# A change to a kernel

A Trainium2 kernel in raw Bass. Each change is traced through the code before it is run; then its result is given, and at the end why.

## The inputs

From the reference program:

~~~python
kernel_name = 'mk_sandwich_d2_jaxref_r8_893c63'
~~~

The reference program's inputs, by name, type and shape:

~~~text
L0_attn_x: float32 [4, 512, 256]
L0_attn_A_log: float32 [256, 16]
L0_attn_D: float32 [256]
L0_attn_W_xproj: float32 [96, 256]
L0_attn_W_dt: float32 [256, 64]
L0_attn_b_dt: float32 [256]
L0_ffn_gamma: float32 [256]
L0_ffn_beta: float32 [256]
L0_ffn_weight: float32 [256, 256]
L0_ffn_bias: float32 [256]
L0_ffn_alpha: float32 [256]
L1_attn_W_delta: float32 [256, 128]
L1_attn_W_dt: float32 [128, 256]
L1_attn_b_dt: float32 [256]
L1_attn_W_B: float32 [256, 16]
L1_attn_W_C: float32 [256, 16]
L1_attn_A_log: float32 [256, 16]
L1_attn_D: float32 [256]
L1_ffn_gate_w: float32 [16, 256]
L1_ffn_w1: float32 [16, 176, 256]
L1_ffn_w2: float32 [16, 256, 176]
L1_ffn_w3: float32 [16, 176, 256]
L1_ffn_sw1: float32 [352, 256]
L1_ffn_sw2: float32 [256, 352]
L1_ffn_sw3: float32 [352, 256]
~~~

## The kernel

This version passes the check below. Parts that the changes do not touch are left out, as marked.

~~~python
import concourse.bass as bass
from concourse import mybir
from contextlib import ExitStack
F32 = mybir.dt.float32
BF16 = mybir.dt.bfloat16
U32 = mybir.dt.uint32
ALU = mybir.AluOpType
ACT = mybir.ActivationFunctionType
AX = mybir.AxisListType
P = 128
D = 256
H = D // P
BATCH, SEQ = 4, 512
T = BATCH * SEQ
C = T // P
CQ = 4
Q = C // CQ
N = 16
# ... lines 19 to 24 left out
EPS = 1e-5
STEPS = BATCH * N
STATE_RING, ABAR_RING, CREP_RING, V_RING, B_RING = 4, 4, 4, 4, 2
PAIR = 2 * N
# ... lines 29 to 36 left out
def sandwich_kernel(nc, x, eye, a_log, d_skip, w_in, w_dt, b_dt, gamma, beta, weight, bias, alpha,
                    gate_wt, upper, counts, w13, w2, w2s, row_id, c_rows, x_sorted, y_tok, out):
    ctx = ExitStack()
    with ctx:
        def sb(name, shape, dt=F32):
            return ctx.enter_context(nc.sbuf_tensor(name, shape, dt))
        def sem(name):
            return ctx.enter_context(nc.semaphore(name))
        X = sb("residual", [P, C, D])
        tok_a = sb("tok_a", [P, C, D])
        feat_a = sb("feat_a", [P, H, T])
        arena = sb("arena", [P, 3 * H * T // 1])
        dtT = arena[:, 0:H * T].rearrange("p (h t) -> p h t", h=H)
# ... lines 50 to 58 left out
        bcT = rings[0:2 * N, ring_end:ring_end + T]
        v_ring = rings[:, ring_end:ring_end + V_RING * CQ * D].rearrange("p (r c d) -> p r c d", r=V_RING, c=CQ)
        dtpT = rings[:, ring_end + T:ring_end + 2 * T]
        bc_rows = [dtpT[RANK[0]:RANK[0] + 2 * N, :], bcT]
# ... lines 63 to 69 left out
        b_tok = sb("b_tok", [P, C, N])
        ident_bf = sb("ident_bf", [P, P], BF16)
        a_sb = [sb(f"a_sb{l}", [P, H, N]) for l in range(2)]
        dskip_sb = [sb(f"dskip_sb{l}", [P, H]) for l in range(2)]
        win_sb = [sb(f"win_sb{l}", [P, H, RANK[l] + 2 * N]) for l in range(2)]
        wdt_sb = [sb(f"wdt_sb{l}", [RANK[l], D]) for l in range(2)]
        bdt_sb = [sb(f"bdt_sb{l}", [P, H]) for l in range(2)]
        gamma_sb, beta_sb, bias_sb, alpha_sb = (sb(f"{n}_sb", [P, H]) for n in ("gamma", "beta", "bias", "alpha"))
# ... lines 78 to 126 left out
        y_k = [tok_a, w13_sb[:, 0].rearrange("p e i -> p (e i)")[:, 0:C * D].rearrange("p (c d) -> p c d", c=C)]
        st6 = sb("st6", [P, C, 6])
        mom, mom_y, mom_r = (sb(n, [P, C, 2]) for n in ("mom", "mom_y", "mom_r"))
        std = sb("std", [P, C])
        rstd, shift = sb("rstd", [P, C]), sb("shift", [P, C])
        std_y, std_r, rstd_y, rstd_r, minus_rstd = (sb(n, [P, C]) for n in ("std_y", "std_r", "rstd_y", "rstd_r", "minus_rstd"))
# ... lines 133 to 150 left out
        both = [ctx.enter_context(nc.psum_tensor(f"both{i}", [P, H * SEQ], F32)) for i in range(B_RING)]
        bank = [both[i // H][:, i % H * SEQ:(i % H + 1) * SEQ] for i in range(H * B_RING)]
# ... lines 153 to 166 left out
        var_ready, std_ready = sem("var_ready"), sem("std_ready")
        scale_ready = sem("scale_ready")
        norm_ready = sem("norm_ready")
        tr_ready, tr_copied = sem("tr_ready"), sem("tr_copied")
        d_ready = sem("d_ready")
# ... lines 172 to 178 stand in the diff
        pre_ready, pre_used = sem("pre_ready"), sem("pre_used")
        exp_ready, w_ready, err_ready, ln_ready = (
            sem(n) for n in ("exp_ready", "w_ready", "err_ready", "ln_ready"))
        dt_ready, u_ready, u0_ready, edge_ready = sem("dt_ready"), sem("u_ready"), sem("u0_ready"), sem("edge_ready")
        half_scanned, half_ready = sem("half_scanned"), sem("half_ready")
        a_exp_ready, a_ready = sem("a_exp_ready"), sem("a_ready")
        bc_copied, btok_ready, btok_copied = sem("bc_copied"), sem("btok_ready"), sem("btok_copied")
# ... lines 186 to 207 left out
                             "tgT_copied", "ty_ready", "ty_copied"))
        y_loaded = [[sem(f"y_loaded{k}{q}") for q in range(Q)] for k in range(2)]
        rows_added = sem("rows_added")
        weights_ready, mix_ready, mixed = sem("weights_ready"), sem("mix_ready"), sem("mixed")
# ... lines 212 to 223 stand in the diff
        combine = [("gates", 1), ("gates", 2), ("m_add", 0), ("m_stat", 0), ("m_norm", 0), ("m_stat", 1), ("m_norm", 1),
                   ("m_out", 0), ("m_stat", 2), ("m_norm", 2), ("m_out", 1), ("m_stat", 3), ("m_norm", 3),
                   ("m_stat", 4), ("m_norm", 4), ("m_out", 2), ("m_out", 3), ("m_out", 4)]
        mix_part = [slice(0, CQ), slice(CQ, 2 * CQ), slice(2 * CQ, 3 * CQ), slice(3 * CQ, 3 * CQ + 2), slice(3 * CQ + 2, C)]
# ... lines 228 to 231 left out
        def norm_of(name):
            return {"y_add": (tok_a, tok_a, y_normed), "f_norm": (tok_a, X, g_normed),
                    "x_norm": (tok_a, X, x_normed), "m_norm": (f_moe, f_moe, m_normed)}[name]
        def f_out(c):
            return f_bank[c // CQ % 2][c % CQ // 2][:, c % 2 * D:(c % 2 + 1) * D]
        def moments(name, l):
            return ((mom_y, std_y, rstd_y) if name[0] == "y" and l == 1 else (mom_r, std_r, rstd_r) if name[0] == "r" else
                    (mom, std, rstd))
        block = ctx.enter_context(nc.Block())
        @block.sync
        def _(sp):
            def load_x(q):
                g = slice(q * CQ, (q + 1) * CQ)
                sp.dma_start(X[:, g, :], x.rearrange("(c p) d -> p c d", p=P)[:, g, :]).then_inc(ld_x[q], 16)
            def load_ssm(l):
                sp.dma_start(win_sb[l][:, :, :], w_in[l].rearrange("(h p) r -> p h r", p=P)).then_inc(ld_win[l], 16)
                sp.dma_start(wdt_sb[l][:, :], w_dt[l]).then_inc(ld_dt[l], 16)
                sp.dma_start(bdt_sb[l][:, :], b_dt[l]).then_inc(ld_dt[l], 16)
# ... lines 250 to 256 left out
            for dst, src in ((gamma_sb, gamma), (beta_sb, beta), (bias_sb, bias), (alpha_sb, alpha)):
# ... lines 258 to 267 left out
            def store_c(l):
                for q in range(Q):
                    t = slice(q * SEQ, (q + 1) * SEQ)
                    sp.wait_ge(bc_copied if l else proj_copied, q + 1)
                    sp.dma_start(c_rows[l][:, t], bc_rows[l][N:2 * N, t]).then_inc(c_stored[q], 16)
# ... lines 273 to 288 left out
            for s in range(STEPS):
                load_c(1, s)
                if s == 0:
                    sp.wait_ge(dt_ready, 2 * BATCH * H)
# ... lines 293 to 312 left out
            for c in range(0, C, 2):
                sp.wait_ge(out_ready, c // 2 + 1)
                sp.dma_start(out.rearrange("(c p) d -> p c d", p=P)[:, c:c + 2, :], X[:, c:c + 2, :]).then_inc(stored, 16)
            sp.wait_ge(stored, 16 * C // 2)
        @block.vector
        def _(dve):
            steps = [0]
            norms = [0]
            stat_of = {}
            def done(ins, times=1):
                steps[0] += times
                return ins.then_inc(dve_done, 1)
            def settle():
                dve.wait_ge(dve_done, steps[0])
            def stat(src, q, ready=None, count=0, each=1, into=mom):
# ... lines 328 to 332 left out
                settle()
# ... lines 334 to 337 left out
                stat_of[q] = norms[0]
            def x_of(c):
                return X[:, c, :]
            def scale(name, q):
                g = mix_part[q] if name == "m_norm" else slice(q * CQ, (q + 1) * CQ)
                dve.wait_ge(std_ready, stat_of[q])
                done(dve.reciprocal(rstd[:, g], std[:, g]))
                settle()
                if name != "x_norm" or use_act(q):
# ... lines 347 to 355 stand in the diff
                settle()
                done(dve.tensor_tensor(kept[:, :], kept[:, :], shift[:, :], ALU.add))
                settle()
                done(dve.scalar_tensor_tensor(kept[:, :], kept[:, :], -1.0, mean_in[:, :], ALU.mult, ALU.subtract))
            def x_scales(q):
                g = slice(q * CQ, (q + 1) * CQ)
                dve.wait_ge(std_ready, stat_of[q])
                dve.reciprocal(x_scale[:, g], std[:, g]).then_inc(x_scaled, 1)
            def softmax():
                done(dve.tensor_copy(weights, top8[:, :, 0:2]))
                settle()
                done(dve.tensor_tensor(gates[:, :, :], gates[:, :, :], top8[:, :, 0:1].to_broadcast([P, C, E + 2]), ALU.subtract))
                settle()
                dve.tensor_tensor(gates[:, :, :], gates[:, :, :], x_scale[:, :].unsqueeze(2).to_broadcast([P, C, E + 2]), ALU.mult)\
                   .then_inc(sm_in, 1)
            def softmax_sums():
                dve.wait_ge(sm_out, 1)
                done(dve.tensor_reduce(row[:, :], gates[:, :, 0:E], AX.X, ALU.add))
                settle()
                done(dve.reciprocal(row[:, :], row[:, :]))
                settle()
                dve.tensor_tensor(weights, weights, row[:, :].unsqueeze(2).to_broadcast([P, C, 2]), ALU.mult)\
                   .then_inc(weights_ready, 1)
            def stage(name, q, l):
# ... lines 380 to 382 left out
                if name == "x_stat":
# ... lines 384 to 392 left out
                elif name == "x_norm" and l < 2:
                    if l == 0:
                        dve.wait_ge(std_ready, stat_of[q])
                        done(dve.reciprocal(rstd[:, g], std[:, g]))
                        settle()
                        done(dve.tensor_copy(mean_in[:, g], mom[:, g, 0]))
                    else:
                        scale(name, q)
                        if use_act(q):
                            return
                    for c in range(q * CQ, (q + 1) * CQ):
                        dve.tensor_scalar(tok_a[:, c, :], X[:, c, :], mom[:, c, 0:1], rstd[:, c:c + 1], ALU.subtract,
                                          ALU.mult).then_inc(norm_ready, 1)
                elif name == "b_cols":
# ... lines 407 to 411 left out
                elif name == "err":
# ... lines 413 to 416 left out
                    for h in range(H):
                        i = k * H + h + 1
                        dve.wait_ge(exp_ready, i)
                        dve.tensor_scalar(w_buf[:, h, t], uT[:, h, t], 1.0, None, ALU.add).then_inc(w_ready, 1)
                    for h in range(H):
                        i = k * H + h + 1
# ... lines 423 to 428 stand in the diff
                elif name == "dt":
                    if q == Q - 1:
                        dve.wait_ge(utr_copied, l * Q * 2 + 2)
                        for h in range(H):
                            dve.tensor_scalar(d_diag[:, h, :], ident[:, :], dskip_sb[l][:, h:h + 1], None, ALU.mult)\
                               .then_inc(d_ready, 1)
                    settle()
                    for h in range(H):
                        dve.wait_ge(ln_ready, k * H + h + 1)
                        dve.tensor_tensor(dtT[:, h, t], dtT[:, h, t], w_buf[:, h, t], ALU.add).then_inc(dt_ready, 1)
                    for h in range(H - 1):
                        dve.wait_ge(dt_ready, k * H + h + 1)
                        dve.tensor_tensor(uT[:, h, t], dtT[:, h, t], feat_a[:, h, t], ALU.mult).then_inc(u0_ready, 1)
                elif name == "y_stat":
# ... lines 443 to 445 left out
                elif name == "y_add":
                    if q >= 2:
                        dve.wait_ge(std_ready, stat_of[q])
                        if l == 1:
                            dve.reciprocal(rstd_y[:, g], std_y[:, g]).then_inc(scale_ready, 1)
                        else:
# ... lines 452 to 459 stand in the diff
                    dve.wait_ge(std_ready, stat_of[q])
                    done(dve.reciprocal(rstd_r[:, g], std_r[:, g]))
                    settle()
                    for c in range(q * CQ, (q + 1) * CQ):
                        dve.scalar_tensor_tensor(X[:, c, :], f_out(c), rstd_r[:, c:c + 1], X[:, c, :], ALU.mult, ALU.add)\
                           .then_inc(r_added, 1)
                elif name == "pick":
# ... lines 467 to 473 left out
                    settle()
                    for c in range(q * CQ, (q + n) * CQ):
                        done(dve.max(top8[:, c, :], gates[:, c, 0:E]))
                    settle()
                    for c in range(q * CQ, (q + n) * CQ):
                        done(dve.max_index(top8i[:, c, :], top8[:, c, :], gates[:, c, 0:E]))
                    settle()
                    done(dve.tensor_copy(top2[:, g, :], top8i[:, g, 0:2]))
                    settle()
# ... lines 483 to 487 left out
                    settle()
                    dve.tensor_tensor(picked[:, g, :], onehot[0][:, g, :], onehot[1][:, g, :], ALU.add).then_inc(onehot_ready, 1)
            def ssm_weights(l):
                dve.wait_ge(ld_ssm[l], 32)
                dve.wait_ge(a_exp_ready, l + 1)
                dve.tensor_scalar(a_sb[l][:, :, :], a_sb[l][:, :, :], -1.0, None, ALU.mult).then_inc(a_ready, 1)
            def b_columns(l):
                dve.wait_ge(btok_ready, l + 1)
                dve.tensor_copy(b_tok[:, :, :], bank[0][:, :].rearrange("p (c k) -> p c k", c=C)[:, :, 0:N])\
                   .then_inc(btok_copied, 1)
            def y_stat_part(l, b, j):
                if j < CQ:
                    dve.wait_ge(ysum_free[b], l * 2 + j // 2 + 1)
                    done(dve.bn_stats(st6[:, b * CQ + j, :], tok_a[:, b * CQ + j, :]))
                else:
                    settle()
# ... lines 504 to 507 left out
                    stat_of[b] = norms[0]
            def y_out(l):
                dve.wait_ge(state_free, l * STEPS + PAIR - 1)
                for j in range(2):
                    c = 2 * j
                    dve.tensor_copy(tok_a[:, c:c + 2, :], ysum_of[0][j][:, :].rearrange("p (c d) -> p c d", c=2))\
                       .then_inc(ysum_free[0], 1)
            def scan(l):
                settle()
                base = l * STEPS
                dve.wait_ge(edge_ready, len(abar_pair))
                for s in range(STEPS):
# ... lines 520 to 524 left out
                    if s < STEPS - 1:
                        dve.tensor_tensor_scan(h_s, decay_s.rearrange("p h t -> p (h t)"), both[s % B_RING][:, :],
                                               0.0, ALU.mult, ALU.add).then_inc(h_ready, 1)
                    else:
                        dve.tensor_tensor_scan(h_s[:, 0:SEQ], decay_s[:, 0], bank[s % B_RING * H][:, :],
                                               0.0, ALU.mult, ALU.add).then_inc(half_scanned, 1)
                        dve.tensor_tensor_scan(h_s[:, SEQ:H * SEQ], decay_s[:, 1], bank[s % B_RING * H + 1][:, :],
                                               0.0, ALU.mult, ALU.add).then_inc(h_ready, 1)
                    if s == STEPS - 2:
                        dve.wait_ge(std_ready, stat_of[1])
                        if l == 0:
                            dve.reciprocal(rstd_y[:, 0:2 * CQ], std_y[:, 0:2 * CQ]).then_inc(scale_ready, 2)
# ... lines 537 to 542 left out
            def ffn_weights():
# ... lines 544 to 548 left out
                settle()
                for h in range(H):
                    done(dve.bn_aggr(mom[:, C - H + h, :], st6[:, C - H + h, :]))
                settle()
                for h in range(H):
                    ins = dve.tensor_scalar(fw_sb[:, h, :], fw_sb[:, h, :], mom[:, C - H + h, 0:1], None, ALU.subtract)
                ins.then_inc(fsign_in, 1)
                dve.wait_ge(fsign_in, 2)
                dve.tensor_tensor(scaled_bias[:, :], bias_sb[:, :], alpha_sb[:, :], ALU.mult).then_inc(bias_ready, 1)
            dve.memset(zeros[:, :], 0.0).then_inc(zeros_ready, 1)
            dve.memset(ones[:, :], 1.0)
            dve.memset(eps_sb[:, :], EPS)
            dve.memset(eps2_sb[:, :], EPS * EPS)
# ... lines 562 to 568 stand in the diff
                stage(name, q, 2)
            shared_done = [0]
            def shared_gates(n):
                for i in range(shared_done[0], shared_done[0] + n):
# ... lines 573 to 575 left out
                    dve.scalar_tensor_tensor(gated[:, c % 2, g * INTER:(g + 1) * INTER], bank[g][:, INTER:2 * INTER],
                                             x_scale[:, c:c + 1], silu[:, g, :], ALU.mult, ALU.mult).then_inc(gated_ready, 1)
# ... lines 578 to 581 left out
            done(dve.tensor_tensor_scan(chunk_end.rearrange("p e c -> p (e c)"), not_first, chunk_count, 0.0, ALU.mult, ALU.add))
            settle()
            done(dve.tensor_tensor(more_rows, chunk_end[:, :, C - 1:C].to_broadcast([P, E, E]),
                                   iota_rows.unsqueeze(1).to_broadcast([P, E, E]), ALU.is_gt))
            settle()
            done(dve.tensor_reduce(tiles_e[:, :], more_rows, AX.X, ALU.add))
            done(dve.tensor_tensor(chunk_end, chunk_end, chunk_count.rearrange("p (e c) -> p e c", e=E), ALU.subtract))
            settle()
            done(dve.tensor_tensor_scan(tile_end[:, :], ones[:, 0:E], tiles_e[:, :], 0.0, ALU.mult, ALU.add))
            settle()
            done(dve.tensor_tensor(row0[:, :], tile_end[:, :], tiles_e[:, :], ALU.subtract))
            settle()
            done(dve.scalar_tensor_tensor(chunk_end, row0[:, :].unsqueeze(2).to_broadcast([P, E, C]), float(P), chunk_end,
                                          ALU.mult, ALU.add))
            settle()
            done(dve.tensor_tensor(slot, work[0][:, 0:C * E].rearrange("p (c e) -> p c e", c=C),
                                   chunk_end.rearrange("p e c -> p c e"), ALU.add))
            shared_gates(2)
            settle()
            for k in range(2):
                done(dve.tensor_tensor(slot_k, slot, onehot[k], ALU.mult))
                settle()
                done(dve.tensor_reduce(slot_f[:, k, :], slot_k, AX.X, ALU.add))
                settle()
# ... lines 606 to 608 left out
            settle()
            done(dve.tensor_reduce(tile_ef[:, :], past_end, AX.X, ALU.add))
            settle()
# ... lines 612 to 615 left out
            settle()
            done(dve.tensor_copy(slot_tile[:, :, :], slot_part[:, :, :]))
            settle()
            for k in range(2):
                done(dve.scalar_tensor_tensor(slot_row[:, k, :], slot_tile[:, k, :], -float(P), slot_f[:, k, :], ALU.mult, ALU.add))
            settle()
            for k in range(2):
# ... lines 623 to 629 left out
                settle()
                dve.tensor_tensor(inv_tile[:, k, :, 0:TILES], inv_tile[:, k, :, TILES:],
                                  iota_block[:, k, :].unsqueeze(2).to_broadcast([P, C, TILES]), ALU.mult).then_inc(inverse_in, 1)
                dve.wait_ge(inverse_in, 2 * k + 1)
                dve.tensor_scalar(inv_tile[:, k, :, TILES:], inv_tile[:, k, :, TILES:], row_sb[:, 0:1], None,
                                  ALU.mult).then_inc(inverse_in, 1)
                shared_gates(2)
            def token_rows():
                dve.wait_ge(inverse_ready, 1)
                done(dve.tensor_copy(inv_sb[:, :], work[1][:, TILES:2 * TILES]))
                settle()
                done(dve.scalar_tensor_tensor(inv_sb[:, :], work[1][:, 0:TILES], float(P), inv_sb[:, :], ALU.mult, ALU.add))
                done(dve.scalar_tensor_tensor(spare_sb[:, :], work[1][:, 0:TILES], 0.0, spare_sb[:, :], ALU.is_equal, ALU.mult))
                settle()
                dve.tensor_tensor(dest[:, :], inv_sb[:, :], spare_sb[:, :], ALU.add).then_inc(rows_ready, 1)
            done(dve.tensor_scalar(spare_sb[:, :], iota_tile, float(P), row_sb[:, 0:1], ALU.mult, ALU.add))
# ... lines 646 to 651 left out
            def tile_gate(at, i):
                dve.wait_ge(tsilu_ready, at(i + 1))
                dve.tensor_tensor(gated[:, i % 2, 0:INTER], silu[:, i % 2, :], bank[i % 2][:, INTER:2 * INTER],
                                  ALU.mult).then_inc(tgated_ready, 1)
# ... lines 656 to 671 left out
            def restore(q):
                dve.wait_ge(rows_normed, C)
                for c in range(q * CQ, (q + 1) * CQ):
                    done(dve.tensor_scalar(X[:, c, :], X[:, c, :], mean_in[:, c:c + 1], None, ALU.add))
# ... lines 676 to 678 left out
            for name, q in combine:
                if name == "m_add":
                    dve.wait_ge(moe_copied, (q + 1) * CQ)
                    for k in range(2):
                        dve.wait_ge(y_loaded[k][q], 16)
                        for c in range(q * CQ, (q + 1) * CQ):
                            dve.scalar_tensor_tensor(f_moe[:, c, :], y_k[k][:, c, :], weights[:, c, k:k + 1], f_moe[:, c, :],
                                                           ALU.mult, ALU.add).then_inc(rows_added, 1)
# ... lines 687 to 689 left out
                elif name == "m_stat":
# ... lines 691 to 695 left out
                    settle()
                    for c in range(g.start, g.stop):
                        ins = dve.bn_aggr(mom[:, c, :], st6[:, c, :])
                    ins.then_inc(var_ready, 1)
                    norms[0] += 1
                    stat_of[q] = norms[0]
                elif name == "m_norm":
                    scale(name, q)
                else:
                    for c in range(mix_part[q].start, mix_part[q].stop, 2):
                        dve.wait_ge(m_normed, c + 2)
                        dve.tensor_tensor(X[:, c:c + 2, :], X[:, c:c + 2, :], f_moe[:, c:c + 2, :], ALU.add).then_inc(out_ready, 1)
        @block.scalar
        def _(act):
            roots, norms = [0], [0]
            def root(g, of=(mom, std), twice=False):
                roots[0] += 1
                act.wait_ge(var_ready, roots[0])
                act.activation(of[1][:, g], of[0][:, g, 1], ACT.Sqrt, bias=eps2_sb[:, 0:1] if twice else eps_sb[:, 0:1],
                               scale=1.0 + EPS if twice else 1.0).then_inc(std_ready, 1)
            def normalise(name, q, l):
                norms[0] += 1
# ... lines 718 to 723 stand in the diff
                    act.wait_ge(shift_ready, (q + 1) * CQ)
                dst, src, signal = norm_of(name)
                for c in range(g.start, g.stop):
                    y = last_y(c) if name == "y_add" and q >= 2 else mix(c) if name == "m_norm" and q else src[:, c, :]
                    if name == "y_add" and l == 1:
                        ins = act.activation(dst[:, c, :], y, ACT.Copy, scale=rstd_y[:, c:c + 1])
                    else:
                        ins = act.activation(dst[:, c, :], y, ACT.Identity, scale=rstd[:, c:c + 1], bias=shift[:, c:c + 1])
                    ins.then_inc(signal, 1)
            def row_norm(c):
                act.wait_ge(x_scaled, c // CQ + 1)
                act.activation(tok_a[:, c, :], X[:, c, :], ACT.Copy, scale=x_scale[:, c:c + 1]).then_inc(rows_normed, 1)
            def stage(name, q, l):
# ... lines 737 to 739 left out
                if name in ("x_stat", "y_stat", "f_stat", "r_stat", "m_stat"):
                    root(mix_part[q] if name == "m_stat" else g, moments(name, l)[0:2], name == "f_stat")
                    if (name, q, l) == ("x_stat", Q - 1, 2):
                        act.preload_act_table_set("silu_and_others")
                elif name in ("y_add", "f_norm", "m_norm") or name == "x_norm" and l == 1 and use_act(q):
                    normalise(name, q, l)
                elif name == "f_mm":
                    if q == 0:
                        act.wait_ge(bias_ready, 1)
                    for h in range(H):
                        act.wait_ge(ffn_ready, q * H + h + 1)
                        act.activation(feat_a[:, h, t], bank[4 + h][:, :], ACT.Identity, scale=alpha_sb[:, h:h + 1],
                                       bias=scaled_bias[:, h:h + 1]).then_inc(scaled, 1)
                elif name == "turn":
                    for h in range(H):
                        act.wait_ge(tr_ready, k * H + h + 1)
                        act.activation(feat_a[:, h, t], turn_bank[l][h][:, :], ACT.Copy).then_inc(tr_copied, 1)
                elif name == "proj":
# ... lines 758 to 766 stand in the diff
                            act.wait_ge(ld_ssm[i], 32)
                            act.activation(a_sb[i][:, :, :], a_sb[i][:, :, :], ACT.Exp).then_inc(a_exp_ready, 1)
                        act.wait_ge(fsign_in, 2)
                        act.activation(fw_sign[:, :, :], fw_sb[:, :, :], ACT.Sign).then_inc(fsign_out, 1)
                elif name == "pre":
                    if q == 0:
                        act.preload_act_table_set("natural_log_exp_and_others")
# ... lines 774 to 786 stand in the diff
                elif name == "u_turn":
                    if l == 0 and q == 0:
# ... lines 789 to 795 stand in the diff
                        act.wait_ge(utr_ready, k * 2 + j + 1)
                        act.activation(tok_a[:, q * CQ + 2 * j:q * CQ + 2 * j + 2, :],
                                       u_bank[l][j][:, :].rearrange("p (c d) -> p c d", c=2), ACT.Copy).then_inc(utr_copied, 1)
                    if q == 1:
                        for b in range(Q):
                            act.wait_ge(c_stored[b], 16 * (l + 1))
                        act.wait_ge(btok_copied, l + 1)
                    if q in (1, 2):
# ... lines 804 to 809 stand in the diff
                    for h in range(H):
                        act.wait_ge(ftr_ready, q * H + h + 1)
                        act.activation(a_signT[:, h, t], bank[2 + h][:, :], ACT.Sign, scale=gamma_sb[:, h:h + 1],
                                       bias=beta_sb[:, h:h + 1]).then_inc(ftr_copied, 1)
# ... lines 814 to 816 left out
                elif name == "x_norm" and l == 2:
                    for c in range(q * CQ, (q + 1) * CQ):
                        row_norm(c)
            def decays(l, s):
                b, n = batch_state(s)
                if n == 0:
                    act.wait_ge(a_ready, l + 1)
                    act.wait_ge(dt_ready, (l * BATCH + b + 2) * H)
                if s >= ABAR_RING:
                    act.wait_ge(h_ready, l * STEPS + s + 2 - ABAR_RING)
                for h in range(H):
                    steps_of = dtT[:, h, b * SEQ:(b + 2) * SEQ].rearrange("p (r t) -> p r t", r=2)
                    act.activation(abar_pair[s // 2 % 2][:, :, h, h:], steps_of[:, :, h:], ACT.Exp,
                                   scale=a_sb[l][:, h, n:n + 1]).then_inc(abar_ready, 1)
            def input_part(l, s):
# ... lines 832 to 834 left out
                for j in range(CQ):
                    c = b * CQ + j
                    dst, src = ((v_ring[:, s % V_RING, j, 0:P], ident[:, :]) if j < diagonals(s) else
                                (v_ring[:, s % V_RING, j, :], tok_a[:, c, :]))
                    ins = act.activation(dst, src, ACT.Copy, scale=b_tok[:, c, n:n + 1])
                ins.then_inc(v_ready, 1)
            def scan(l):
                act.wait_ge(utr_copied, (l + 1) * Q * 2)
                for s in range(V_RING, STEPS, 2):
                    input_part(l, s)
                    input_part(l, s + 1)
                    if s == PAIR + SUM_LAG + 1:
                        act.wait_ge(state_free, l * STEPS + PAIR)
                        for j in range(2):
                            c = CQ + 2 * j
                            act.activation(tok_a[:, c:c + 2, :], ysum_of[1][j][:, :].rearrange("p (c d) -> p c d", c=2), ACT.Copy)\
                               .then_inc(ysum_free[1], 1)
                    decays(l, s)
            for name, q in in_turn(into_ssm, range(Q)):
                stage(name, q, 0)
            def first_norms(l):
                act.preload_act_table_set("sqrt_and_others")
                for b in range(2):
                    root(slice(b * CQ, (b + 1) * CQ), moments("y", l)[0:2])
                for b in range(2):
# ... lines 860 to 868 stand in the diff
                if name not in ("y_stat", "y_add") or q >= 2:
                    stage(name, q, 2)
            def mix_weights(first):
# ... lines 872 to 874 left out
                for n in range(first, min(first + 3, 2 * C)):
                    ins = act.activation(mix_diag[n], ident[:, :], ACT.Copy, scale=weights[:, n // 2, n % 2:n % 2 + 1])
                    if n % (2 * CQ) == 2 * CQ - 1:
                        ins.then_inc(mix_ready, 1)
            def shared(lo, hi):
                for c in range(lo, hi + 2):
                    if c < hi:
                        for g in range(2):
                            act.wait_ge(up_ready, 2 * c + g + 1)
                            act.wait_ge(x_scaled, c // CQ + 1)
                            act.activation(silu[:, g, :], bank[g][:, 0:INTER], ACT.Silu, scale=x_scale[:, c:c + 1])\
                               .then_inc(silu_ready, 1)
                    if lo <= c - 1 < hi:
                        k = (c - 1) % 2
                        act.wait_ge(gT_ready, c)
                        act.activation(gatedT[:, k, 0:2, :], bank[2 + k][:, 0:2 * P].rearrange("p (a b) -> p a b", a=2), ACT.Copy)
                        act.activation(gatedT[0:SR, k, 2, :], bank[2 + k][0:SR, 2 * P:3 * P], ACT.Copy).then_inc(gT_copied, 1)
                        if c == C:
                            act.preload_act_table_set("sqrt_and_others")
                    if c - 2 >= lo:
# ... lines 895 to 897 left out
                        act.activation(f_moe[:, c - 2, :], ysum[c % 2][:, 0:D], ACT.Copy).then_inc(moe_copied, 1)
                        if c == SHARED_FIRST - 1:
                            stage("softmax", 0, 2)
# ... lines 901 to 904 left out
            def turned_out(k):
                act.activation(gatedT[:, k, 0, :], bank[2 + k][:, 0:P], ACT.Copy)
                return act.activation(gatedT[0:IR, k, 3, :], bank[2 + k][0:IR, P:2 * P], ACT.Copy)
# ... lines 908 to 920 left out
            for name, q in combine[1:]:
                stage(name, q, 2)
        @block.gpsimd
        def _(pool):
            def product(l):
                for s in range(STEPS):
                    pool.wait_ge(crep_loaded[s % CREP_RING], 16 * (l * STEPS // CREP_RING + s // CREP_RING + 1))
                    if s == STEPS - 1:
                        pool.wait_ge(half_scanned, l + 1)
                        h_first = state[:, s % STATE_RING, 0:SEQ]
                        pool.tensor_tensor(h_first, h_first, crep[:, s % CREP_RING, :], ALU.mult).then_inc(half_ready, 1)
                        pool.wait_ge(h_ready, l * STEPS + s + 1)
                        h_second = state[:, s % STATE_RING, SEQ:H * SEQ]
                        pool.tensor_tensor(h_second, h_second, crep[:, s % CREP_RING, :], ALU.mult).then_inc(hc_ready, 1)
# ... lines 935 to 938 left out
                    pool.tensor_tensor(h_both, h_both, c_row, ALU.mult).then_inc(hc_ready, 1)
            def stage(name, q, l):
                g = slice(q * CQ, (q + 1) * CQ)
                if name == "y_add":
                    for c in range(q * CQ, (q + 1) * CQ):
                        pool.wait_ge(y_normed, (l - 1) * C + c + 1)
                        pool.tensor_tensor(X[:, c, :], X[:, c, :], tok_a[:, c, :], ALU.add).then_inc(y_added, 1)
                elif name == "dt":
                    k = l * Q + q
                    t = slice(q * SEQ, (q + 1) * SEQ)
                    pool.wait_ge(dt_ready, (k + 1) * H)
                    pool.tensor_tensor(uT[:, H - 1, t], dtT[:, H - 1, t], feat_a[:, H - 1, t], ALU.mult).then_inc(u_ready, 1)
            for decay in abar_pair:
                pool.memset(decay[:, :, H - 1, 0:1], 0.0).then_inc(edge_ready, 1)
# ... lines 953 to 959 stand in the diff
                stage(name, q, 2)
            pool.wait_ge(h_ready, 2 * STEPS)
            pool.memset(gatedT[:, :, :, :], 0.0).then_inc(gT_cleared, 1)
            pool.wait_ge(sorted_zeroed, 16 * TILES)
            for k in range(2):
                pool.wait_ge(slots_ready, k + 1)
                for c in range(C):
# ... lines 967 to 969 left out
                    pool.indirect_dma_start(out=x_sorted, out_offset=bass.IndirectOffsetOnAxis(ap=slot_u[k][:, c:c + 1], axis=0),
                                            in_=tok_a[:, c, :], in_offset=None).then_inc(sorted_ready, 16)
# ... lines 972 to 977 left out
        def _(pe):
            idle_turns = {("turn", 0): 16, ("turn", 1): 22, ("gate", 0): 2, ("turn", 2): 6, ("gate", 1): 4, ("turn", 3): 6,
# ... lines 980 to 985 left out
            def stage(name, q, l):
# ... lines 987 to 989 left out
                    stay_busy(idle_turns[name, q], bank[5 if y_two_read[0] else 3])
                if name == "turn":
                    y_two_read[0] = l == 2 and q >= 2
# ... lines 993 to 1001 stand in the diff
                    if l == 1 and q == 0:
                        pe.wait_ge(scaled, Q * H)
                    if l == 2 and q == 0:
# ... lines 1005 to 1012 left out
                elif name == "proj":
# ... lines 1014 to 1020 left out
                    if k > Q:
                        pe.wait_ge(bc_copied, k - Q)
                    pe.wait_ge(tr_copied, (k + 1) * H)
                    for j, (lo, hi) in enumerate([(0, r), (r, r + 2 * N)] if l else [(0, r + 2 * N)]):
# ... lines 1025 to 1027 left out
                        ins.then_inc(proj_ready, 1)
                elif name == "pre":
                    pe.wait_ge(proj_copied, k + 1)
                    if q == 0:
                        pe.wait_ge(ld_dt[l], 32)
                        if l:
# ... lines 1034 to 1039 stand in the diff
                elif name == "b_cols":
                    if q == 1:
                        b_columns(l)
                elif name == "dt" and l == 0 and q == 0:
# ... lines 1044 to 1054 left out
                elif name == "u_turn":
# ... lines 1056 to 1062 left out
                            for h in range(H):
                                ins = pe.transpose(u_bank[l][j][:, (i * H + h) * P:(i * H + h + 1) * P],
                                                   uT[:, h, c * P:(c + 1) * P], ident[:, :])
                        ins.then_inc(utr_ready, 1)
# ... lines 1067 to 1073 stand in the diff
                        for j in range(CQ):
                            ins = pe.transpose(bank[2 + h][:, j * P:(j + 1) * P], tok_a[:, q * CQ + j, h * P:(h + 1) * P],
                                               ident[:, :])
                        ins.then_inc(ftr_ready, 1)
                elif name == "f_mm":
# ... lines 1079 to 1088 left out
                elif name == "f_back":
# ... lines 1090 to 1101 left out
            def scan(l):
                base = l * STEPS
                def inputs(s):
# ... lines 1105 to 1107 left out
                    for h in range(H):
                        for j in range(CQ):
                            o = both[s % B_RING][:, h * SEQ + j * P:h * SEQ + (j + 1) * P]
                            if j < diagonals(s):
                                c = batch_state(s)[0] * CQ + j
                                pe.matmul(o, tok_a[:, c, h * P:(h + 1) * P], v_ring[:, s % V_RING, j, 0:P], start=True, stop=True)
# ... lines 1114 to 1118 left out
                def total(s):
# ... lines 1120 to 1133 left out
                    for h in range(H):
                        if s == STEPS - 1:
                            pe.wait_ge(hc_ready, base + s + 1) if h else pe.wait_ge(half_ready, l + 1)
                        for j in range(CQ):
                            ins = pe.matmul(y_part(b, j, h), state[:, s % STATE_RING, h * SEQ + j * P:h * SEQ + (j + 1) * P],
                                            ident[:, :], start=n == 0 and h == 0 and j % 2 == 0, stop=n == N - 1, is_transpose=True,
                                            skip_group_check=True)
                    ins.then_inc(state_free, 1)
# ... lines 1142 to 1147 stand in the diff
                    if s == 1:
                        stage("u_turn", Q - 1, l)
                    if s >= SUM_LAG:
                        total(s - SUM_LAG)
# ... lines 1152 to 1160 left out
            def b_columns(l):
                pe.wait_ge(bc_copied if l else proj_copied, Q)
                lo = 0 if l else RANK[0]
                for c in range(C):
                    ins = pe.transpose(bank[0][:, c * 2 * N:(c + 1) * 2 * N], bc_rows[l][:, c * P:(c + 1) * P],
                                       ident[lo:lo + 2 * N, lo:lo + 2 * N])
                ins.then_inc(btok_ready, 1)
            pe.wait_ge(ld_ident, 16)
            for name, q in in_turn(into_ssm, range(Q)):
# ... lines 1170 to 1178 stand in the diff
            def up(xT, e, k):
                for h in range(H):
                    ins = pe.matmul(bank[k][:, 0:2 * INTER], xT[h], w13_sb[:, h, e, :], start=h == 0, stop=h == H - 1)
                return ins
            def turn(k):
# ... lines 1184 to 1255 left out
            def tile_step(at, i):
# ... lines 1257 to 1269 left out
                if i >= 0:
                    pe.wait_ge(tgated_ready, at(i + 1))
                    turn(i % 2).then_inc(tgT_ready, 1)
# ... lines 1273 to 1286 left out
            shared(SHARED_FIRST, C)
            pe.wait_ge(moe_copied, C)
            for q in range(Q - 1, len(mix_part)):
                shared_part(q)
# ... lines 1291 to 1297 stand in the diff
    return 2 if 1 <= batch_state(s)[1] <= 2 * CQ else 3
def in_turn(stages, batches=range(Q - 1, -1, -1)):
    for step in range(len(stages) + Q - 1):
        for q in batches:
            if 0 <= step - q < len(stages):
                yield stages[step - q], q
# ... lines 1304 to 1316 left out
def run_tiles(engine, step, begin=-2):
    first = UNROLLED
    rounds = (TILES - 2 - first) // LOADS
    for i in range(begin, first):
        step(Tile(), i)
    with engine.Fori(0, rounds) as m:
        for k in range(LOADS):
            step(Tile(m), first + k)
    for i in range(first + rounds * LOADS, TILES):
        step(Tile(), i)
def kernel(**inputs):
# ... lines 1328 to 1334 left out
    arrays = {
# ... lines 1336 to 1344 left out
        **{n: i[f"L0_ffn_{n}"].reshape(H, P).T for n in ("gamma", "beta", "bias", "alpha")},
# ... lines 1346 to 1358 left out
    ap["c_rows"] = [nc.dram_tensor(f"c_rows{l}", (N, T), F32, kind="Internal").ap() for l in range(2)]
# ... lines 1360 to 1363 left out
    return r.results[0]["out"].reshape(BATCH, SEQ, D)
~~~

## The check

Each version is built for the chip and then run in the instruction-level simulator with its race detector on. The run must end, and the outputs must be finite and agree with the reference within bounds. A version can fail by a data race, a semaphore race, a deadlock, NaN or inf, wrong values, a read of memory that it has not written, or a refusal by the build. The simulator fills memory that was never written with NaN and refuses most reads of bytes that still belong to an earlier tile.

## Change 1, to the kernel above

~~~diff
--- before.py
+++ after.py
@@ -172,7 +172,8 @@
         ftr_ready, ftr_copied = sem("ftr_ready"), sem("ftr_copied")
         y_normed, x_normed, m_normed, y_added, r_added = (
             sem(n) for n in ("y_normed", "x_normed", "m_normed", "y_added", "r_added"))
-        shift_ready, bias_ready = sem("shift_ready"), sem("bias_ready")
+        shift_ready, bias_ready, minus_ready = sem("shift_ready"), sem("bias_ready"), sem("minus_ready")
+        g_first, relu_ready = sem("g_first"), sem("relu_ready")
         g_normed, x_scaled, rows_normed = sem("g_normed"), sem("x_scaled"), sem("rows_normed")
         scaled, ftok_ready = sem("scaled"), sem("ftok_ready")
         proj_ready, proj_copied = sem("proj_ready"), sem("proj_copied")
@@ -212,12 +213,27 @@
         inverse_in, inverse_ready, rows_ready = sem("inverse_in"), sem("inverse_ready"), sem("rows_ready")
         out_ready = sem("out_ready")
         into_ssm = ["x_stat", "x_norm", "turn", "proj", "pre", "err", "log", "b_cols", "dt", "u_turn"]
-        out_of_ssm = ["y_stat", "y_add"]
-        ffn = ["f_stat", "f_norm", "f_turn", "f_mm", "f_back", "r_stat", "r_add"]
-        middle = list(in_turn(out_of_ssm + ffn + into_ssm, range(Q)))
         first_y = [("y_stat", 0), ("y_stat", 1), ("y_add", 0), ("y_add", 1), ("y_stat", 2), ("y_stat", 3), ("y_add", 2)]
-        first_f = [("y_add", 0), ("y_add", 1), ("y_stat", 2), ("y_stat", 3), ("y_add", 2), ("y_add", 3), ("f_stat", 0), ("f_norm", 0)]
-        middle = first_f + [step for step in middle if step not in first_f + first_y]
+        vector_middle = [
+            ("y_stat", 2), ("y_stat", 3), ("y_add", 2), ("f_stat", 0), ("f_stat", 1), ("y_add", 3), ("f_norm", 0), ("f_stat", 2),
+            ("f_norm", 1), ("f_norm", 2), ("f_stat", 3), ("r_stat", 0), ("r_add", 0), ("f_norm", 3), ("x_stat", 0), ("r_stat", 1),
+            ("x_norm", 0), ("r_add", 1), ("r_stat", 2), ("x_stat", 1), ("r_add", 2), ("x_norm", 1), ("r_stat", 3), ("x_stat", 2),
+            ("r_add", 3), ("x_stat", 3), ("x_norm", 2), ("relu", 0), ("x_norm", 3), ("err", 0), ("relu", 1), ("dt", 0), ("err", 1),
+            ("relu", 2), ("dt", 1), ("err", 2), ("relu", 3), ("dt", 2), ("err", 3), ("b_cols", 1), ("dt", 3)]
+        scalar_middle = [
+            ("y_stat", 2), ("y_add", 2), ("y_stat", 3), ("f_stat", 0), ("f_stat", 1), ("y_add", 3), ("f_turn", 0), ("f_stat", 2),
+            ("f_mm", 0), ("f_turn", 1), ("f_norm", 2), ("f_stat", 3), ("r_stat", 0), ("f_mm", 1), ("f_turn", 2), ("f_norm", 3),
+            ("x_stat", 0), ("f_mm", 2), ("r_stat", 1), ("f_turn", 3), ("f_mm", 3), ("r_stat", 2), ("turn", 0), ("x_stat", 1),
+            ("x_norm", 1), ("proj", 0), ("r_stat", 3), ("x_stat", 2), ("bc", 0), ("turn", 1), ("x_stat", 3), ("pre", 0), ("proj", 1),
+            ("exp", 0), ("bc", 1), ("turn", 2), ("pre", 1), ("log", 0), ("exp", 1), ("proj", 2), ("turn", 3), ("log", 1), ("bc", 2),
+            ("pre", 2), ("exp", 2), ("proj", 3), ("log", 2), ("bc", 3), ("pre", 3), ("u_turn", 0), ("exp", 3), ("decays", 1),
+            ("log", 3), ("u_turn", 1), ("u_turn", 2), ("u_turn", 3)]
+        tensor_middle = [
+            ("f_turn", 0), ("f_mm", 0), ("f_turn", 1), ("f_back", 0), ("f_mm", 1), ("f_turn", 2), ("f_back", 1), ("f_mm", 2),
+            ("f_turn", 3), ("f_back", 2), ("f_mm", 3), ("turn", 0), ("f_back", 3), ("proj", 0), ("turn", 1), ("pre", 0), ("proj", 1),
+            ("turn", 2), ("pre", 1), ("proj", 2), ("turn", 3), ("pre", 2), ("proj", 3), ("pre", 3), ("u_turn", 0), ("b_cols", 1),
+            ("u_turn", 1), ("u_turn", 2)]
+        pool_middle = [("y_add", q) for q in range(Q)] + [("dt", q) for q in range(Q)]
         last = first_y + [("x_stat", 0), ("turn", 0), ("y_add", 3), ("turn", 1), ("x_stat", 1), ("gate", 0), ("turn", 2),
                 ("x_stat", 2), ("gate", 1), ("pick", 0), ("turn", 3), ("x_stat", 3), ("gate", 2), ("pick", 1),
                 ("gate", 3), ("pick", 2), ("x_norm", 0)]
@@ -347,9 +363,7 @@
                     dve.scalar_tensor_tensor(shift[:, g], mom[:, g, 0], -1.0, rstd[:, g], ALU.mult, ALU.mult)\
                        .then_inc(scale_ready, 1)
             def y_scale(g, n):
-                done(dve.reciprocal(rstd[:, g], std[:, g]))
-                settle()
-                dve.tensor_scalar(minus_rstd[:, g], rstd[:, g], -1.0, None, ALU.mult).then_inc(scale_ready, n)
+                dve.reciprocal(rstd[:, g], std[:, g]).then_inc(scale_ready, n)
             def keep():
                 done(dve.scalar_tensor_tensor(kept[:, :], mom_y[:, :, 0], 1.0, rstd_y[:, :], ALU.mult, ALU.mult))
                 done(dve.scalar_tensor_tensor(shift[:, :], mom_r[:, :, 0], 1.0, rstd_r[:, :], ALU.mult, ALU.mult))
@@ -423,6 +437,8 @@
                         dve.wait_ge(w_ready, i)
                         dve.scalar_tensor_tensor(uT[:, h, t], w_buf[:, h, t], -1.0, uT[:, h, t], ALU.add,
                                                  ALU.subtract).then_inc(err_ready, 1)
+                    if l:
+                        dve.wait_ge(relu_ready, (q + 1) * H)
                     for h in range(H):
                         dve.wait_ge(err_ready, k * H + h + 1)
                         done(dve.tensor_tensor(dtT[:, h, t], dtT[:, h, t], uT[:, h, t], ALU.subtract))
@@ -452,8 +468,20 @@
                             y_scale(g, 1)
                 elif name == "f_stat":
                     stat(x_of, q, y_added, q * CQ)
+                elif name == "f_norm" and q < 2:
+                    dve.wait_ge(std_ready, stat_of[q])
+                    done(dve.reciprocal(rstd[:, g], std[:, g]))
+                    settle()
+                    for c in range(q * CQ, (q + 1) * CQ):
+                        dve.tensor_scalar(tok_a[:, c, :], X[:, c, :], mom[:, c, 0:1], rstd[:, c:c + 1], ALU.subtract,
+                                          ALU.mult).then_inc(g_first, 1)
                 elif name == "f_norm":
                     scale(name, q)
+                elif name == "relu":
+                    for h in range(H):
+                        dve.wait_ge(pre_used, k * H + h + 1)
+                        dve.tensor_scalar(dtT[:, h, t], bank[2 + h][:, :], bdt_sb[l][:, h:h + 1], 0.0, ALU.add, ALU.max)\
+                           .then_inc(relu_ready, 1)
                 elif name == "r_stat":
                     stat(f_out, q, ftok_ready, q * 2, 2, mom_r)
                 elif name == "r_add":
@@ -562,7 +590,7 @@
             for name, q in in_turn(into_ssm, range(Q)):
                 stage(name, q, 0)
             scan(0)
-            for name, q in middle:
+            for name, q in vector_middle:
                 stage(name, q, 1)
             scan(1)
             for name, q in last:
@@ -718,6 +746,8 @@
                 act.wait_ge(scale_ready, norms[0])
                 g = mix_part[q] if name == "m_norm" else slice(q * CQ, (q + 1) * CQ)
                 if name == "y_add" and l == 2:
+                    act.activation(minus_rstd[:, g], rstd[:, g], ACT.Copy, scale=-1.0).then_inc(minus_ready, 1)
+                    act.wait_ge(minus_ready, q + 1)
                     for c in range(g.start, g.stop):
                         act.activation(shift[:, c:c + 1], mom[:, c, 0:1], ACT.Identity, scale=minus_rstd[:, c:c + 1],
                                        bias=kept[:, c:c + 1]).then_inc(shift_ready, 1)
@@ -758,9 +788,9 @@
                     act.wait_ge(proj_ready, 2 * k + 1 - Q if l else k + 1)
                     r = RANK[1] if l else RANK[0] + 2 * N
                     act.activation(dtpT[0:r, t], bank[0][0:r, :], ACT.Copy).then_inc(proj_copied, 1)
-                    if l:
-                        act.wait_ge(proj_ready, 2 * k + 2 - Q)
-                        act.activation(bcT[:, t], bank[1][0:2 * N, :], ACT.Copy).then_inc(bc_copied, 1)
+                elif name == "bc":
+                    act.wait_ge(proj_ready, 2 * k + 2 - Q)
+                    act.activation(bcT[:, t], bank[1][0:2 * N, :], ACT.Copy).then_inc(bc_copied, 1)
                 elif name == "b_cols":
                     if l == 0 and q == 0:
                         for i in range(2):
@@ -774,13 +804,15 @@
                         act.wait_ge(ld_dt[l], 32)
                     for h in range(H):
                         act.wait_ge(pre_ready, k * H + h + 1)
-                        act.activation(dtT[:, h, t], bank[2 + h][:, :], ACT.Relu, bias=bdt_sb[l][:, h:h + 1])
+                        if l == 0:
+                            act.activation(dtT[:, h, t], bank[2 + h][:, :], ACT.Relu, bias=bdt_sb[l][:, h:h + 1])
                         act.activation(uT[:, h, t], bank[2 + h][:, :], ACT.Abs, bias=bdt_sb[l][:, h:h + 1])\
                            .then_inc(pre_used, 1)
+                if name == ("exp" if l else "pre"):
                     for h in range(H):
                         act.wait_ge(pre_used, k * H + h + 1)
                         act.activation(uT[:, h, t], uT[:, h, t], ACT.Exp, scale=-1.0).then_inc(exp_ready, 1)
-                elif name == "log":
+                if name == "log":
                     for h in range(H):
                         act.wait_ge(err_ready, k * H + h + 1)
                         act.activation(w_buf[:, h, t], w_buf[:, h, t], ACT.Ln).then_inc(ln_ready, 1)
@@ -789,7 +821,7 @@
                         act.wait_ge(fwT_ready, 1)
                         act.activation(fw_signT[:, :, :], bank[1][:, 0:D].bitcast(BF16).rearrange("p (h d) -> p h d", h=H),
                                        ACT.Copy).then_inc(fwT_copied, 1)
-                    if q == 1:
+                    if q == 1 and l == 0:
                         for s in range(0, ABAR_RING, 2):
                             decays(l, s)
                     for j in range(2):
@@ -804,6 +836,9 @@
                         act.wait_ge(utr_copied, l * Q * 2 + 4)
                         input_part(l, 2 * q - 2)
                         input_part(l, 2 * q - 1)
+                elif name == "decays":
+                    for s in range(0, ABAR_RING, 2):
+                        decays(l, s)
                 elif name == "f_turn":
                     if q == 0:
                         act.wait_ge(ld_ffn, 80)
@@ -860,9 +895,8 @@
                     normalise("y_add", b, l)
             scan(0)
             first_norms(1)
-            for name, q in middle:
-                if name not in ("y_stat", "y_add") or q >= 2:
-                    stage(name, q, 1)
+            for name, q in scalar_middle:
+                stage(name, q, 1)
             scan(1)
             first_norms(2)
             for name, q in last:
@@ -953,7 +987,7 @@
             for name, q in in_turn(into_ssm, range(Q)):
                 stage(name, q, 0)
             product(0)
-            for name, q in middle:
+            for name, q in pool_middle:
                 stage(name, q, 1)
             product(1)
             for name, q in last:
@@ -993,9 +1027,9 @@
                     if l == 0:
                         pe.wait_ge(norm_ready, (q + 1) * CQ)
                     elif l == 1 and use_act(q):
-                        pe.wait_ge(x_normed, (q // 2 + 1) * CQ)
+                        pe.wait_ge(x_normed, CQ)
                     elif l == 1:
-                        pe.wait_ge(norm_ready, (Q + q // 2 + 1) * CQ)
+                        pe.wait_ge(norm_ready, (Q + q + (q == 0)) * CQ)
                     else:
                         pe.wait_ge(y_added, C + (q + 1) * CQ)
                     src = X if l == 2 else tok_a
@@ -1034,6 +1068,8 @@
                             pe.wait_ge(ftr_copied, Q * H)
                     if k:
                         pe.wait_ge(pre_used, k * H)
+                    if k > Q:
+                        pe.wait_ge(relu_ready, q * H)
                     for h in range(H):
                         pe.matmul(bank[2 + h][:, :], wdt_sb[l][:, h * P:(h + 1) * P], dtpT[0:RANK[l], t],
                                   start=True, stop=True).then_inc(pre_ready, 1)
@@ -1067,7 +1103,7 @@
                     if q < len(turns_behind_u):
                         stay_busy(turns_behind_u[q], bank[5 if l else 7])
                 elif name == "f_turn":
-                    pe.wait_ge(g_normed, (q + 1) * CQ)
+                    pe.wait_ge(g_normed, (q - 1) * CQ) if q >= 2 else pe.wait_ge(g_first, (q + 1) * CQ)
                     if q:
                         pe.wait_ge(ftr_copied, q * H)
                     for h in range(H):
@@ -1142,6 +1178,8 @@
                 if l == 0:
                     pe.wait_ge(fwT_copied, 1)
                 pe.wait_ge(pre_used, (l + 1) * BATCH * H)
+                if l:
+                    pe.wait_ge(relu_ready, BATCH * H)
                 pe.wait_ge(utr_copied, l * Q * 2 + 4)
                 for s in range(STEPS):
                     inputs(s)
@@ -1170,9 +1208,8 @@
                 if (name, q) != ("u_turn", Q - 1):
                     stage(name, q, 0)
             scan(0)
-            for name, q in middle:
-                if (name, q) != ("u_turn", Q - 1):
-                    stage(name, q, 1)
+            for name, q in tensor_middle:
+                stage(name, q, 1)
             scan(1)
             for name, q in last:
                 stage(name, q, 2)
@@ -1291,7 +1328,7 @@
             for q in range(1, len(mix_part)):
                 routed_part(q)
 def use_act(q):
-    return q % 2 == 1
+    return q == 1
 def batch_state(s):
     return s // PAIR * 2 + s % 2, s % PAIR // 2
 def diagonals(s):
~~~

### Trace

1. Hunks in order.
 - Semaphores `minus_ready`, `g_first` and `relu_ready` are added.
 - `middle` becomes four engine lists.
 - `y_scale` loses `minus_rstd` and a `settle()`.
 - `err` gains a `relu_ready` wait for l=1.
 - DVE `f_norm` for q<2 writes `tok_a`. DVE `relu` reads banks 2 and 3 and writes `dtT`.
 - ACT computes `minus_rstd`. `bc`, `exp` and `decays` become separate ACT stages, and the l=1 Relu leaves ACT.
 - Pool takes `pool_middle`.
 - PE waits change in turn, pre, `f_turn` and scan.
 - `use_act` is now true for q=1 only.

2. Do the `std_ready` tickets still match? The DVE statistics run y2 y3 f0 f1 f2 f3 r0 x0 r1 r2 x1 r3 x2 x3. The ACT roots run y2 y3 f0 f1 f2 f3 r0 x0 r1 r2 x1 r3 x2 x3. The sequences are equal, so each `var_ready` count finds its own batch.

3. `scale_ready`: DVE increments for y_add2, y_add3, f_norm2, f_norm3, x_norm1. `f_norm` 0 and 1 bypass `scale`, and x_norm 0, 2 and 3 call `scale` without the increment. ACT calls `normalise` for y_add2, y_add3, f_norm2, f_norm3, x_norm1. The counts match.

4. Normalised-chunk waits.
 - `g_first` needs 4 and 8 for f_turn 0 and 1, and DVE supplies four per batch.
 - `g_normed` needs (q-1)*4, which is 4 and 8 for q=2 and 3. ACT supplies f_norm2 and then f_norm3.
 - `norm_ready` holds 16 from layer 0. `(Q + q + (q == 0)) * CQ` gives 20, 24 and 28 for q=0, 2, 3, and DVE normalises in the order 0, 2, 3.
 - `x_normed` needs 4, from q=1 alone.

5. DVE `f_norm` q<2 operands: `rstd` is settled. `mom` is complete because `std_ready` follows `var_ready`. Could Pool still be reading `tok_a[g]`? `stat(x_of, q, y_added, q * CQ)` ran first, and the Pool increment follows its read. The later `x_norm(q)` overwrite comes after f_turn, f_mm, f_back and r_add, a semaphore chain. It closes.

6. Relu by hand, q=0, k=4. ACT Abs on bank 2 increments `pre_used` to 9, and DVE waits for `k * H + h + 1` = 9 before reading bank 2. ACT may then be on bank 3, a different bank. PE pre(1) waits for `pre_used` 10 and `relu_ready` 2. Pre(3) waits for 14 and 6, and scan(1) waits for 16 and 8. The PSUM page of the Trainium skill makes two engines on one bank and quadrant an error; these waits separate every pair here.

7. `dtT` after the relu: `err` waits `relu_ready` (q+1)*2 before subtracting, and relu(q) precedes err(q) in `vector_middle` for all four q. The waits on VectorE matter because the automatic DRAIN after each of its ops does not make a same-engine read safe. `bdt_sb` arrives through ACT's `ld_dt` wait and then `pre_used`. PSUM as the one tensor input, a [P,1] scalar and an immediate are legal.

8. ACT control flow: `if name == ("exp" if l else "pre")` breaks the elif chain. For l=0 "pre" takes the Relu, the Abs and then the Exp, as before. For l=1 "pre" stops at Abs and "exp" runs later. The third chain has no name already handled in the first: its `x_norm` is l==2 only. `decays` for l=0 still runs in u_turn 1.

9. Could early `decays` (before log 3) hit `w_buf` or `dtT` too soon? It waits for `dt_ready` (4+0+2)*2 = 12, so dt 0 and dt 1 are done. Those come before err 2 and err 3 on DVE, and need log 0 and log 1, both earlier on ACT. The ring layout is left out. The old order ran decays in u_turn 1 with no wait on dt 3, so overlap with `w_buf` of batch 3 would already have been unordered.

10. Deadlock walk, FFN. ACT f_stat2 needs Pool y_add2, fed by ACT y_add2 earlier. ACT r_stat0 needs f_back0, which needs f_mm0, earlier on ACT. ACT x_stat0 needs only r_add0. PE f_turn3 needs g_normed 8, from ACT f_norm3, whose scale follows r_add0. ACT r_stat2 needs PE f_back2, before PE f_mm3. PE turn0 waits `scaled` 8, from ACT f_mm3, whose PE half is earlier.

11. Deadlock walk, SSM entry. PE f_back3 stands after turn0, and ACT r_stat3 stands after ACT proj0. The waits of PE proj are partly left out. If one demanded r_add3, a cycle would form; a demand for r_add2 would not. The printed `bc_copied`, k-Q = 1 for proj1, is met by ACT bc0. Pre0 needs proj_copied of batch 0. DVE relu0 precedes x_norm3, yet it needs only pre0, before PE turn3. DVE relu2 follows err1, which needs ACT exp1, before pre2. ACT u_turn0 needs PE pre3, whose `relu_ready` 6 comes before DVE err2.

12. The tail: DVE dt3 waits for `utr_copied` 10, from ACT u_turn0, and for log3, which stands before u_turn1. ACT u_turn1 waits for `btok_copied` 2: DVE b_cols follows err3, fed by exp3. PE b_cols waits for `bc_copied` 4, and ACT bc3 is earlier. PE leaves u_turn3 to scan s==1, while ACT u_turn3 closes its list, as in the old split. No cycle appears.

13. `feat_a` overwritten by ACT turn while f_back reads it? Turn0 writes batch 0, and f_back0 completed before r_add0. Turn3 follows f_back3 on PE, and matmuls complete in program order. It closes.

14. ACT `minus_rstd`: it is written, then `minus_ready` q+1 is awaited. Calls run q=0, 1, 2, 3 with values 1..4. `rstd` is covered by `scale_ready`, and ACT's shift waits remain.

15. The removed `settle()` in `y_scale` used to also cover `kept`, written by `keep()`'s last `done`. Does any later settle stand between them? `y_stat_part` settles before its aggregation and `var_ready`, which precedes `std_ready` and `y_scale`. The place of the `keep()` call is left out.

16. Weighing: no printed line yields a certain fault. A residual risk is the unseen proj wait. The riskiest new access is DVE's read of banks 2 and 3, closed by `pre_used` before it and `relu_ready` behind it. The forecast is a pass.

Verdict before the run: it passes the check (chance of passing: 75 in 100).

### Result

The version passed the check. It also gave the right result on a Trainium2 chip.

## Why change 1 passed

A near version failed with a data race:

~~~text
PsumBankConflict: PSUM bank conflict (core 0): DVE READ(both1) and the earlier Activation READ(both1) both use PSUM bank 2, partitions 0-31, and nothing orders them: the earlier instruction is Activation instruction #449 and engine DVE is only synchronized with Activation instructions through #444.
Prior Instruction I-2921 : ACT Activation wait:S[pre_ready]>=9 out=[dt.float32@arena_set+4096:[[12288, 128], [1, 512]]] in=[dt.float32@both1_set:[[1024, 128], [1, 512]], dt.float32@bdt_sb1_set:[[2, 128], [1, 1]], 1, 0] func=ActivationFunctionType.Abs  update:S[pre_used]++1
[cut]
~~~

From that version to this one:

~~~diff
--- before.py
+++ after.py
@@ -480,5 +480,5 @@
                 elif name == "relu":
                     for h in range(H):
-                        dve.wait_ge(pre_ready, k * H + h + 1)
+                        dve.wait_ge(pre_used, k * H + h + 1)
                         dve.tensor_scalar(dtT[:, h, t], bank[2 + h][:, :], bdt_sb[l][:, h:h + 1], 0.0, ALU.add, ALU.max)\
                            .then_inc(relu_ready, 1)
~~~

The easiest place to break was the moved Relu. In layer 1, ACT takes `Abs` from `bank[2 + h]`, while DVE now takes the Relu from that same bank. Both are reads, but the skill's PSUM page counts two engines' reads of one bank and quadrant as a collision.

The line that separates them is `dve.wait_ge(pre_used, k * H + h + 1)`. ACT's `Abs` itself carries `.then_inc(pre_used, 1)`. At k=4, h=0 DVE waits for 9, the value ACT reaches when that read completes.

The near version waited on `pre_ready` instead. That semaphore reports only PE's matmul, so ACT and DVE were both released at 9. The message names this pair: DVE READ(both1) against I-2921, an `Abs` that waits `pre_ready>=9` and updates `pre_used`, both on PSUM bank 2. DVE was synchronized with ACT only through #444, and the read was #449.

The bank's next writer is also held. PE pre waits `pe.wait_ge(relu_ready, q * H)` for q 1 to 3, and scan(1) waits for `BATCH * H` = 8. The deciding rule comes from the message and the skill page alike. The kernel before the change had both of these reads on ACT, so no second engine read the bank at this stage. The final version also ran correctly on a chip.

The trace in hindsight. Step 6 decided it: it took the bank shared by `Abs` and the Relu, recounted `pre_used` as 9, and followed PE's waits of 10 and 2, 14 and 6, 16 and 8. Steps 9, 11 and 15 rested on left-out lines: the ring layout, the waits of PE proj, and where `keep()` is called. Step 9 named that `("decays", 1)` now precedes `("log", 3)` on ACT, but for `w_buf` of batch 3 it leaned on the old order instead of the layout. The pass shows no deadlock at proj and no fault reported from the early decays or the removed `settle()`, with the chip run giving the right result too.

To carry over. When one of two reads of a PSUM bank moves to another engine, check that it waits on the first reader's completion and not only on the matmul's, and that the next matmul into the bank waits for both readers.
